# A change to a kernel

A Trainium2 kernel in raw Bass. Each change is traced through the code before it is run; then its result is given, and at the end why.

## The inputs

From the reference program:

~~~python
kernel_name = 'mk_lm_tower_d1_tok_ids512_r4_2d9d74'
~~~

The reference program's inputs, by name, type and shape:

~~~text
x: int32 [16, 256]
L0_tok_conv_w: float32 [128, 8000, 3]
L0_attn_W_qk: float32 [128, 128]
L0_attn_W_v: float32 [128, 128]
L0_attn_b_v: float32 [128]
L0_ffn_Wr: float32 [128, 4]
L0_ffn_br: float32 [4]
L0_ffn_Wgate: float32 [4, 128, 4]
L0_ffn_bgate: float32 [4, 4]
L0_ffn_W1: float32 [16, 128, 512]
L0_ffn_W3: float32 [16, 128, 512]
L0_ffn_W2: float32 [16, 512, 128]
~~~

## The kernel

This version passes the check below. Parts that the changes do not touch are left out, as marked.

~~~python
from contextlib import ExitStack
import concourse.bass as bass
from concourse import mybir
F32 = mybir.dt.float32
F32R = mybir.dt.float32r
BF16 = mybir.dt.bfloat16
I32 = mybir.dt.int32
ALU = mybir.AluOpType
ACT = mybir.ActivationFunctionType
AX = mybir.AxisListType
P = 128
D = 128
TAPS = 3
VOCAB = 8000
BATCHES, SEQ = 16, 256
TOKENS = BATCHES * SEQ
TILES_IN = TOKENS // P
CHUNKS = 8
TC = TILES_IN // CHUNKS
BC = BATCHES // CHUNKS
GROUPS, PER_GROUP = 4, 4
EXPERTS = GROUPS * PER_GROUP
SETS = GROUPS + 1
SLOTS = 4
HID = 512
HK = HID // P
KEEP = 0.9
EPS = 1e-5
SCALE = float(D) ** -0.5
SLOPE = 0.5
MASKED = -3.0e38
REC = D + EXPERTS + 1
REGION = TOKENS + P
TILES = 144
SPARE = TILES - TOKENS * SLOTS // P
SENT_ROWS = EXPERTS * REGION + SPARE * P
RING = 4
AHEAD = TILES - RING
PART = EXPERTS * HID // CHUNKS
PIECES = 2 * PART // 512
LAST_CHUNKS = 8
FRONT = (CHUNKS - 2) // 2
VECTOR_PER_PASS = 2 * (27 + 3 * BC)
def tower_kernel(nc, ids, embedding, w_qk, w_v_t, b_v, w_route, w_gate, b_route, b_gate, w1, w3, w2, out):
    ctx = ExitStack()
    with ctx:
        def sb(name, shape, dt=F32):
            return ctx.enter_context(nc.sbuf_tensor(name, shape, dt))
        def sem(name):
            return ctx.enter_context(nc.semaphore(name))
        bank = [ctx.enter_context(nc.psum_tensor(f"bank{n}", [P, 512], F32)) for n in range(8)]
        sent = nc.dram_tensor("sent", [SENT_ROWS, REC], F32, kind="Internal").ap()
        sums = [nc.dram_tensor(f"sums{n}", [TOKENS + P, D], F32, kind="Internal").ap() for n in range(2)]
        START = -(-nc.sbuf_base // 32) * 32
        WEIGHTS = EXPERTS * HID
        sb("weights_space", [P, 4 * WEIGHTS + TC * P])
        def within(name, floats_in, shape, dt=F32):
            return nc.alloc_sbuf_tensor_at(name, shape, dt, offset=START + 4 * floats_in)
        w_high = [within(f"w{n}_high", i * WEIGHTS, [P, WEIGHTS], F32R) for i, n in enumerate((1, 3))]
        w_low = [within(f"w{n}_low", (2 + i) * WEIGHTS, [P, WEIGHTS], F32R) for i, n in enumerate((1, 3))]
        w_raw = [within(f"w{n}_raw", (2 + i) * WEIGHTS, [P, WEIGHTS]) for i, n in enumerate((1, 3))]
        LATE_FROM = EXPERTS * HID * (CHUNKS - 2) // CHUNKS
        late = [i * WEIGHTS + LATE_FROM for i in range(2)]
        assert 2 * 2 * TC * D == WEIGHTS - LATE_FROM and TC * D + 3 * 2 * SEQ == WEIGHTS - LATE_FROM
        ident = sb("ident", [P, P])
        from_before = sb("from_before", [P, P])
        from_after = sb("from_after", [P, P])
        last_to_first = sb("last_to_first", [P, P])
        first_to_last = sb("first_to_last", [P, P])
        earlier = sb("earlier", [P, P], BF16)
        ones = sb("ones", [P, P], BF16)
# ... lines 72 to 86 left out
        gather_ids = sb("gather_ids", [P, 2, TC], I32)
        taps_of = sb("taps", [P, 2, TC, TAPS * D])
        h_of = within("h", late[0], [P, 2, TC, D])
        stats = sb("stats", [P, 2, TC, 6])
        half_sums = sb("half_sums", [P, 4, 2, TC])
# ... lines 92 to 95 left out
        xn = within("xn", late[1], [P, TC, D])
        xT = within("xT", late[1] + TC * D, [P, 2, SEQ])
        qT = within("qT", late[1] + TC * D + 2 * SEQ, [P, 2, SEQ])
        v = within("v", late[1] + TC * D + 4 * SEQ, [P, 2, SEQ])
        attention_work = sb("attention_work", [P, 3, 2, 3 * P])
        scores, probs, pT = (attention_work[:, n, :, :] for n in range(3))
# ... lines 102 to 108 left out
        NS = TC * SETS
# ... lines 110 to 151 left out
        xsT = within("xsT", 4 * WEIGHTS, [P, 2, 2, P], F32R)
        assert TC == 4 and RING <= TC and 5 * HID + RING * D <= 2 * TC * TAPS * D
        xs = rows_of[:, 0]
        taps_space = taps_of[:, :, :, :].rearrange("p a t n -> p (a t n)")
        gated = taps_space[:, 0:2 * HID].rearrange("p (r n) -> p r n", r=2)
        hid = taps_space[:, 2 * HID:4 * HID].rearrange("p (r n) -> p r n", r=2)
# ... lines 158 to 172 left out
        send_begun = sem("send_begun")
        embedded = sem("embedded")
        h_ready = sem("h_ready")
        stats_ready = sem("stats_ready")
        var_ready = sem("var_ready")
# ... lines 178 to 190 left out
        pv_done = sem("pv_done")
        h1_ready = sem("h1_ready")
        h1_stored = [sem(f"h1_stored{n}") for n in range(2)]
        x2_ready = sem("x2_ready")
# ... lines 195 to 201 left out
        rows_copied = sem("rows_copied")
        rows_ready = sem("rows_ready")
        rows_sent = [sem(f"rows_sent{n}") for n in range(2)]
        vector_step = sem("vector_step")
# ... lines 206 to 221 left out
        down_done = sem("down_done")
        y_ready = sem("y_ready")
        y_free = sem("y_free")
        added = [sem(f"added{n}") for n in range(2)]
# ... lines 226 to 229 left out
        def by_chunk(rows):
            return rows.rearrange("(c p t) n -> c p t n", p=P, c=LAST_CHUNKS)
        def older(c, b, n=BC):
            return c * n + max(b - 1, 0)
        block = ctx.enter_context(nc.Block())
        @block.sync
        def _(sp):
            sp.dma_start(ids_sb[:, :], ids).then_inc(ids_in, 16)
            for par in range(2):
                sp.sem_inc(h1_stored[par], 16)
            for dst, src in (
                (wqk_sb[:, :], w_qk), (wvt_sb[:, :], w_v_t), (bv_sb[:, :], b_v.partition_broadcast(P)),
# ... lines 242 to 254 left out
            with sp.Fori(0, CHUNKS // 2) as i:
                for par in range(2):
                    c = i * 2 + par
                    sp.wait_ge(h1_ready, c * BC + BC)
                    sp.dma_start(sums[0][bass.ds(c * (TC * P), TC * P), :].rearrange("(t p) n -> p t n", p=P),
                                 h1_of[:, par]).then_inc(h1_stored[par], 16)
# ... lines 261 to 272 left out
            def load(t, ring):
                row = sp.value_load(tile_row[0:1, bass.ds(t, 1)], min_val=0, max_val=SENT_ROWS - P)
                sp.dma_start(xs[:, ring, :], sent[bass.ds(row, P), :]).then_inc(xs_in[ring], 16)
# ... lines 276 to 290 left out
        def _(pool):
            steps = [0]
            def step(ins):
                steps[0] += 1
                ins.then_inc(pool_step, 1)
            def settle():
                pool.wait_ge(pool_step, steps[0])
            def gather(par):
                for t in range(TC):
                    nc.gpsimd.indirect_dma_start(
                        out=taps_of[:, par, t, :], out_offset=None, in_=embedding[:, :],
                        in_offset=bass.IndirectOffsetOnAxis(ap=gather_ids[:, par, t:t + 1], axis=0)
                    ).then_inc(gathered[par], 16)
# ... lines 304 to 309 left out
            def next_gather(c, par, embedded_before):
                if embedded_before is not None:
                    pool.wait_ge(embedded, embedded_before)
                pool.tensor_copy(gather_ids[:, par, :], ids_sb[:, bass.ds(c * TC, TC)]).then_inc(gather_ids_ready, 1)
                pool.wait_ge(gather_ids_ready, c)
                pool.sem_inc(gather_begun, 1)
                gather(par)
            for m in (ident, from_before, from_after, last_to_first, first_to_last):
# ... lines 318 to 327 left out
            settle()
            pool.sem_inc(shifts_ready, 1)
            next_gather(1, 1, None)
            step(nc.gpsimd.memset(ones[:, :], 1.0))
# ... lines 332 to 357 left out
            settle()
            pool.sem_inc(constants_ready, 1)
            def next_send(c, par):
                pool.wait_ge(rows_ready, c + 2)
                pool.sem_inc(send_begun, 1)
                send(par)
            next_gather(2, 0, BC)
# ... lines 365 to 368 left out
            for c in range((CHUNKS - 3) // 2 * 2, CHUNKS):
                if c + 3 < CHUNKS:
                    next_gather(c + 3, (c + 3) % 2, (c + 2) * BC)
                next_send(c, c % 2)
            pool.sem_inc(y_free, 2)
            pool.wait_ge(zeros_stored, 32)
            for par in range(2):
                pool.wait_ge(h1_stored[par], 16 * CHUNKS // 2 + 16)
            def add(t, n, added_before):
                pool.wait_ge(y_ready, t + 2)
                if added_before is not None:
                    pool.wait_ge(added[n % 2], added_before)
                pool.sem_inc(y_free, 1)
                nc.gpsimd.indirect_dma_start(
                    out=sums[n % 2][:, :], out_offset=bass.IndirectOffsetOnAxis(ap=add_to[:, n:n + 1], axis=0),
                    in_=y[:, n, :], in_offset=None, compute_op=ALU.add).then_inc(added[n % 2], 16)
# ... lines 385 to 390 left out
                add(TILES - 2 + n, RING - 2 + n, 16 * (TILES // 2 - 1))
        @block.scalar
        def _(act):
            def copy_xT(c, b):
                act.wait_ge(xn_transposed, c * BC + b + 1)
                act.wait_ge(scores_done, older(c, b))
                nc.scalar.copy(xT[:, b % 2, :], bank[2][:, 0:SEQ]).then_inc(xT_ready, 1)
            def copy_qT(c, b):
                act.wait_ge(q_done, c * BC + b + 1)
                nc.scalar.copy(qT[:, b % 2, :], bank[3][:, 0:SEQ]).then_inc(qT_ready, 1)
            def exponentials(c, b):
                act.wait_ge(max_ready, c * BC + b + 1)
                act.wait_ge(probs_transposed, older(c, b))
                act.wait_ge(h1_ready, older(c, b))
                nc.scalar.activation(probs[:, b % 2, 0:P], scores[:, b % 2, 0:P], ACT.Exp,
                                     bias=neg_max[:, b % 2, 0:1], accum_out=row_sum[:, b % 2, 0:1])
                nc.scalar.activation(probs[:, b % 2, P:], scores[:, b % 2, P:], ACT.Exp,
                                     bias=neg_max[:, b % 2, 1:2], accum_out=row_sum[:, b % 2, 1:2]
                                     ).then_inc(probs_ready, 1)
            def copy_pT(c, b):
                act.wait_ge(probs_transposed, c * BC + b + 1)
                act.wait_ge(pv_done, older(c, b))
                nc.scalar.copy(pT[:, b % 2, :], bank[6][:, 0:3 * P]).then_inc(pT_ready, 1)
            def split(c, par, loads, piece):
                if piece == 0:
                    act.wait_ge(weights_in[par], loads)
                n, at = piece % 2, bass.ds(c * PART + piece // 2 * HID, HID)
                nc.scalar.copy(w_high[n][:, at], w_raw[n][:, at]).then_inc(high_ready, 1)
            def embeddings(c, par):
                for b in range(BC):
                    act.wait_ge(embedded, c * BC + b + 1)
                    nc.scalar.copy(h_of[:, par, 2 * b:2 * b + 2, :].rearrange("p t n -> p (t n)"),
                                   bank[b][:, 0:SEQ]).then_inc(h_ready, 1)
            def roots(which, count):
                act.wait_ge(var_ready, count)
                nc.scalar.activation(std[:, which, :], var[:, which, :], ACT.Sqrt, bias=eps[:, 0:1],
                                     scale=0.25).then_inc(std_ready, 1)
            def copies(c, b):
                copy_xT(c, b)
                copy_qT(c, b)
            def attend_and_choose(k, par, loads, b_too):
                if b_too:
                    exponentials(k + 1, 0)
                act.wait_ge(shifted_ready, k + 1)
                nc.scalar.activation(choice[:, :, :], shifted[:, :, :], ACT.Exp).then_inc(choice_ready, 1)
                if b_too:
                    copy_pT(k + 1, 0)
                    exponentials(k + 1, 1)
                    copy_pT(k + 1, 1)
                if loads is not None:
                    for piece in range(PIECES // 2):
                        split(k, par, loads, piece)
            def prepare(k, par, loads, sent_before, a_too, embed_too=True):
                if a_too and embed_too:
                    act.wait_ge(h1_ready, k * BC + BC)
                    embeddings(k + 2, par)
                roots(slice(0, 2) if a_too else slice(1, 2), k + 3)
                if a_too:
                    copies(k + 2, 0)
                act.wait_ge(x2_transposed, k + 2)
                act.wait_ge(logits_done, k + 1)
                nc.scalar.copy(x2T[:, :], bank[0][:, :]).then_inc(x2T_ready, 1)
                if a_too:
                    copies(k + 2, 1)
                if sent_before is not None:
                    act.wait_ge(rows_sent[1 - par], sent_before)
                nc.scalar.copy(rows_of[:, 1 - par, :, 0:D], x2[:, :, :]).then_inc(rows_copied, 1)
                if loads is not None:
                    for piece in range(PIECES // 2, PIECES):
                        split(k, par, loads, piece)
            embeddings(0, 0)
            act.wait_ge(constants_ready, 1)
            roots(slice(0, 1), 1)
            embeddings(1, 1)
            for b in range(BC):
                copies(0, b)
            for b in range(BC):
                exponentials(0, b)
                copy_pT(0, b)
            prepare(-1, 1, None, None, True, embed_too=False)
            per_half = 16 * TC * SLOTS
            attend_and_choose(0, 0, 32, True)
            prepare(0, 0, 32, None, True)
            with act.Fori(0, FRONT - 1) as i:
                for n in range(2):
                    k, par, loads = i * 2 + (n + 1), 1 - n, i * 32 + 32 * (n + 1)
                    attend_and_choose(k, par, loads, True)
                    prepare(k, par, loads, i * per_half + per_half, True)
            attend_and_choose(CHUNKS - 3, 1, 32 * FRONT, True)
            prepare(CHUNKS - 3, 1, 32 * FRONT, FRONT * per_half, True)
            attend_and_choose(CHUNKS - 2, 0, None, True)
            prepare(CHUNKS - 2, 0, None, FRONT * per_half, False)
            attend_and_choose(CHUNKS - 1, 1, None, False)
            act.wait_ge(x2_ready, CHUNKS)
            for par in range(2):
                act.wait_ge(h1_stored[par], 16 * CHUNKS // 2 + 16)
            act.wait_ge(scores_done, CHUNKS * BC)
            act.wait_ge(pv_done, CHUNKS * BC)
            for c in (CHUNKS - 2, CHUNKS - 1):
                for piece in range(PIECES):
                    split(c, c % 2, 16 * CHUNKS, piece)
            def copy_xsT(t, ring):
                act.wait_ge(xs_transposed, t + 1)
                nc.scalar.copy(xsT[:, ring % 2, 0, :], bank[6][:, 0:P]).then_inc(xsT_high, 1)
            def silu(t, ring):
                act.wait_ge(gate_done, t + 1)
                nc.scalar.activation(gated[:, ring % 2, :], bank[ring % 2][:, :], ACT.Silu).then_inc(gated_ready, 1)
            def step(j, n, rest):
                if rest > 1:
                    silu(j + 1, n + 1)
                act.wait_ge(low_transposed, j + 1)
                nc.scalar.copy(hidT[:, 0:HID // 2], bank[4][:, 0:HID // 2]).then_inc(hidT_low, 1)
                if rest > 2:
                    copy_xsT(j + 2, n + 2)
            copy_xsT(0, 0)
            copy_xsT(1, 1)
            silu(0, 0)
            with act.Fori(0, AHEAD // RING) as i:
                for n in range(RING):
                    step(i * RING + n, n, RING)
            for n in range(RING):
                step(AHEAD + n, n, RING - n)
            for c in range(LAST_CHUNKS):
                act.wait_ge(out_ready, c + 1)
                act.dma_start(by_chunk(out.rearrange("b s n -> (b s) n"))[c], sum_parts[0][:, c]).then_inc(out_stored, 16)
            act.wait_ge(out_stored, 16 * LAST_CHUNKS)
        @block.vector
        def _(dve):
            steps = [0]
            before = [0]
            def link(ins):
                steps[0] += 1
                ins.then_inc(vector_step, 1)
                dve.wait_ge(vector_step, before[0] + steps[0])
            def cells(ap, shape):
                return ap.broadcast_to(shape)
            tt, ts, stt = nc.vector.tensor_tensor, nc.vector.tensor_scalar, nc.vector.scalar_tensor_tensor
            def values_and_scores(c, b):
                dve.wait_ge(v_done, c * BC + b + 1)
                dve.wait_ge(pv_done, older(c, b))
                tt(v[:, b % 2, :].rearrange("p (t n) -> p t n", t=2),
                   bank[5][:, 0:SEQ].rearrange("p (t n) -> p t n", t=2),
                   cells(bv_sb[:, :].unsqueeze(1), [P, 2, D]), ALU.add).then_inc(v_ready, 1)
                dve.wait_ge(scores_done, c * BC + b + 1)
                dve.wait_ge(probs_ready, older(c, b))
                link(stt(scores[:, b % 2, :], bank[4][:, 0:3 * P], SCALE, position_bias[:, :],
                         ALU.mult, ALU.add))
                nc.vector.tensor_reduce(neg_max[:, b % 2, 0:1], scores[:, b % 2, 0:P], AX.X, ALU.max, negate=True)
                nc.vector.tensor_reduce(neg_max[:, b % 2, 1:2], scores[:, b % 2, P:], AX.X, ALU.max,
                                        negate=True).then_inc(max_ready, 1)
            def residual(c, par, b, stored):
                h, h1 = h_of[:, par], h1_of[:, par]
                if b == 0 and stored is not None:
                    dve.wait_ge(h1_stored[par], stored + 16)
                dve.wait_ge(probs_ready, c * BC + b + 1)
                link(nc.vector.reciprocal(row_inv[:, b % 2, :], row_sum[:, b % 2, :]))
                dve.wait_ge(pv_done, c * BC + b + 1)
                for t in range(2):
                    last = stt(h1[:, 2 * b + t, :], bank[7][:, t * D:(t + 1) * D], row_inv[:, b % 2, t:t + 1],
                               h[:, 2 * b + t, :], ALU.mult, ALU.add)
                link(last)
                for t in range(2):
                    last = nc.vector.bn_stats(stats[:, 1, 2 * b + t, :], h1[:, 2 * b + t, :])
                last.then_inc(h1_ready, 1)
            def moments(which):
                summed, apart, squares, square = (half_sums[:, n, which, :] for n in range(4))
                of = stats[:, which]
                tt(summed, of[:, :, :, 1], of[:, :, :, 4], ALU.add)
                tt(apart, of[:, :, :, 1], of[:, :, :, 4], ALU.subtract)
                link(tt(squares, of[:, :, :, 2], of[:, :, :, 5], ALU.add))
                ts(mean[:, which, :], summed, 0.5, None, ALU.mult)
                link(tt(square, apart, apart, ALU.mult))
                stt(var[:, which, :], squares, 4.0 / D, square, ALU.mult, ALU.add).then_inc(var_ready, 1)
            all4 = [P, NS, PER_GROUP]
            def shifted_logits(c):
                dve.wait_ge(logits_done, c + 1)
                link(tt(logits[:, :, :].rearrange("p (t g) e -> p t (g e)", g=SETS),
                        bank[3][:, 0:TC * SETS * PER_GROUP].rearrange("p (t n) -> p t n", t=TC),
                        cells(router_b[:, :].unsqueeze(1), [P, TC, SETS * PER_GROUP]), ALU.add))
                link(nc.vector.tensor_reduce(set_max[:, :], logits[:, :, :], AX.X, ALU.max))
                tt(shifted[:, :, :], logits[:, :, :], cells(set_max[:, :].unsqueeze(2), all4),
                   ALU.subtract).then_inc(shifted_ready, 1)
            def softmaxes(c):
                dve.wait_ge(choice_ready, c + 1)
                link(nc.vector.tensor_reduce(set_sum[:, :], choice[:, :, :], AX.X, ALU.add))
                link(nc.vector.reciprocal(set_inv[:, :], set_sum[:, :]))
                link(tt(choice[:, :, :], choice[:, :, :], cells(set_inv[:, :].unsqueeze(2), all4), ALU.mult))
            def pair(n):
                return beats[:, :, n:n + 1]
            slots = slot[:, :, :, :].rearrange("p t g e -> p t (g e)")
            def choose():
                for i, at in ((0, 0), (1, 3), (2, 5)):
                    n = PER_GROUP - 1 - i
                    last = tt(beats[:, :, at:at + n], cells(choice[:, :, i:i + 1], [P, NS, n]),
                              choice[:, :, i + 1:], ALU.is_ge)
                link(last)
                tt(part[:, :, 0:1], pair(0), pair(1), ALU.add)
                tt(part[:, :, 1:2], pair(3), pair(4), ALU.add)
                tt(part[:, :, 2:3], pair(1), pair(3), ALU.add)
                link(tt(part[:, :, 3:4], pair(2), pair(4), ALU.add))
                tt(rank[:, :, 0:1], part[:, :, 0:1], pair(2), ALU.add)
                stt(rank[:, :, 1:2], pair(0), 2.0, part[:, :, 1:2], ALU.add, ALU.subtract)
                stt(rank[:, :, 2:3], part[:, :, 2:3], 1.0, pair(5), ALU.add, ALU.subtract)
                link(tt(rank[:, :, 3:4], part[:, :, 3:4], pair(5), ALU.add))
                link(ts(rank[:, :, 0:1], rank[:, :, 0:1], -1.0, 3.0, ALU.mult, ALU.add))
                ts(far[:, :, :], rank[:, :, :], 2.0, 8.0, ALU.is_ge, ALU.mult)
                ts(is_first[:, :, :], rank[:, :, :], 0.0, None, ALU.is_equal)
                link(ts(is_second[:, :, :], rank[:, :, :], 1.0, None, ALU.is_equal))
                far_of = far[:, :, :].rearrange("p (t g) e -> p t g e", g=SETS)
                rank_of = rank[:, :, :].rearrange("p (t g) e -> p t g e", g=SETS)
                stt(group_slot[:, :, :], rank_of[:, :, GROUPS, :], 2.0, far_of[:, :, GROUPS, :], ALU.mult, ALU.add)
                link(tt(slot[:, :, :, :], rank_of[:, :, 0:GROUPS, :], far_of[:, :, 0:GROUPS, :], ALU.add))
                link(tt(slot[:, :, :, :], slot[:, :, :, :],
                        cells(group_slot[:, :, :].unsqueeze(3), [P, TC, GROUPS, PER_GROUP]), ALU.add))
                ts(chosen[:, :, :], slots, float(SLOTS), None, ALU.is_lt).then_inc(chosen_ready, 1)
            def weigh_first():
                tt(part[:, :, :], choice[:, :, :], is_first[:, :, :], ALU.mult)
                link(tt(shifted[:, :, :], choice[:, :, :], is_second[:, :, :], ALU.mult))
                nc.vector.tensor_reduce(p_first[:, :], part[:, :, :], AX.X, ALU.add)
                link(nc.vector.tensor_reduce(p_second[:, :], shifted[:, :, :], AX.X, ALU.add))
                link(tt(both[:, :], p_first[:, :], p_second[:, :], ALU.add))
                link(stt(kept[:, :], both[:, :], KEEP, p_second[:, :], ALU.is_le, ALU.mult))
            def weigh_last(c, par):
                tt(shifted[:, :, :], is_second[:, :, :], cells(kept[:, :].unsqueeze(2), all4), ALU.mult)
                link(stt(kept_sum[:, :], kept[:, :], 1e-9, p_first[:, :], ALU.add, ALU.add))
                tt(part[:, :, :], part[:, :, :], shifted[:, :, :], ALU.add)
                link(nc.vector.reciprocal(kept_inv[:, :], kept_sum[:, :]))
                shares = share[:, :, :, :].rearrange("p t g e -> p (t g) e")
                link(tt(shares, part[:, :, :], cells(kept_inv[:, :].unsqueeze(2), all4), ALU.mult))
                link(ts(group_share[:, :, :], share[:, :, GROUPS, :], float(GROUPS) ** -0.5, None, ALU.mult))
                dve.wait_ge(rows_copied, c + 1)
                tt(rows_of[:, par, :, D:D + EXPERTS].rearrange("p t (g e) -> p t g e", g=GROUPS),
                   share[:, :, 0:GROUPS, :],
                   cells(group_share[:, :, :].unsqueeze(3), [P, TC, GROUPS, PER_GROUP]), ALU.mult)
                nc.vector.tensor_copy(rows_of[:, par, :, REC - 1], token_number[:, bass.ds(c * TC, TC)])
            def locate(c, par):
                dve.wait_ge(places_done, c + 1)
                link(tt(place[:, :, :], bank[6][:, 0:TC * EXPERTS].rearrange("p (t e) -> p t e", t=TC),
                        cells(next_row[:, :].unsqueeze(1), [P, TC, EXPERTS]), ALU.add))
                tt(next_row[:, :], next_row[:, :], bank[6][:, TC * EXPERTS:(TC + 1) * EXPERTS], ALU.add)
                for s in range(SLOTS):
                    last = stt(place_of[:, s], slots, float(s), place[:, :, :], ALU.is_equal, ALU.mult)
                link(last)
                link(nc.vector.tensor_reduce(place_in[:, :, :], place_of[:, :, :, :], AX.X, ALU.add))
                nc.vector.tensor_copy(send_to_of[:, par], place_in[:, :, :]).then_inc(rows_ready, 1)
            def split(c, number, piece):
                n, at = piece % 2, bass.ds(c * PART + piece // 2 * HID, HID)
                dve.wait_ge(high_ready, number * PIECES + (piece + 1))
                tt(w_low[n][:, at], w_raw[n][:, at], w_high[n][:, at].bitcast(F32),
                   ALU.subtract).then_inc(low_ready, 1)
            def embedding_stats(c, par):
                for b in range(BC):
                    dve.wait_ge(h_ready, c * BC + b + 1)
                    for t in (2 * b, 2 * b + 1):
                        last = nc.vector.bn_stats(stats[:, 0, t, :], h_of[:, par, t, :])
                return last
            def normalised(out, which, of, t):
                return ts(out[:, t, :], of[:, t, :], mean[:, which, t:t + 1], rstd[:, which, t:t + 1],
                          ALU.subtract, ALU.mult)
            def normalise(c, par):
                dve.wait_ge(xn_transposed, c * BC)
                for t in range(TC):
                    last = normalised(xn, 0, h_of[:, par], t)
                    if t % 2:
                        last.then_inc(xn_ready, 1)
            def normalise_again(c, par):
                dve.wait_ge(x2_transposed, c)
                dve.wait_ge(rows_copied, c)
                for t in range(TC):
                    last = normalised(x2, 1, h1_of[:, par], t)
                last.then_inc(x2_ready, 1)
            def attend_and_choose(k, par, stored, b_too):
                shifted_logits(k)
                softmaxes(k)
                if b_too:
                    residual(k + 1, 1 - par, 0, stored)
                choose()
                if b_too:
                    residual(k + 1, 1 - par, 1, None)
            def prepare(k, par, a_too, routed, splits):
                if a_too:
                    link(embedding_stats(k + 2, par))
                else:
                    dve.wait_ge(h1_ready, k * BC + 2 * BC)
                moments(slice(0, 2) if a_too else slice(1, 2))
                if routed:
                    weigh_first()
                if splits:
                    for piece in range(PIECES // 2):
                        split(k, k, piece)
                dve.wait_ge(std_ready, k + 3)
                which = slice(0, 2) if a_too else slice(1, 2)
                link(nc.vector.reciprocal(rstd[:, which, :], std[:, which, :]))
                if a_too:
                    normalise(k + 2, par)
                normalise_again(k + 1, 1 - par)
                if routed:
                    weigh_last(k, par)
                if a_too:
                    values_and_scores(k + 2, 0)
                if routed:
                    locate(k, par)
                if a_too:
                    values_and_scores(k + 2, 1)
                if splits:
                    for piece in range(PIECES // 2, PIECES):
                        split(k, k, piece)
            dve.sem_inc(rows_ready, 1)
            dve.sem_inc(y_ready, 1)
            link(embedding_stats(0, 0))
            moments(slice(0, 1))
            dve.wait_ge(std_ready, 1)
            link(nc.vector.reciprocal(rstd[:, 0, :], std[:, 0, :]))
            normalise(0, 0)
            dve.wait_ge(constants_ready, 1)
            dve.wait_ge(front_weights_in, 16 * 7)
            for b in range(BC):
                values_and_scores(0, b)
            for b in range(BC):
                residual(0, 0, b, None)
            prepare(-1, 1, True, False, False)
            counted = steps[0]
            with dve.Fori(0, FRONT) as i:
                before[0], steps[0] = i * VECTOR_PER_PASS + counted, 0
                for par in range(2):
                    attend_and_choose(i * 2 + par, par, (i + par) * 16, True)
                    prepare(i * 2 + par, par, True, True, True)
            assert steps[0] == VECTOR_PER_PASS, steps[0]
            before[0], steps[0] = counted + FRONT * VECTOR_PER_PASS, 0
            attend_and_choose(CHUNKS - 2, 0, FRONT * 16, True)
            prepare(CHUNKS - 2, 0, False, True, False)
            attend_and_choose(CHUNKS - 1, 1, None, False)
            weigh_first()
            weigh_last(CHUNKS - 1, 1)
            locate(CHUNKS - 1, 1)
            by_tile = [1, TILES, EXPERTS]
            nc.vector.tensor_copy(pad_start[:, :], next_row[0:1, :]).then_inc(regions_ready, 1)
            link(tt(count[:, :], next_row[0:1, :], region_start[0:1, :], ALU.subtract))
            link(ts(count_i[:, :], count[:, :], float(P - 1), None, ALU.add))
            link(ts(tiles_i[:, :], count_i[:, :], P.bit_length() - 1, None, ALU.logical_shift_right))
            link(nc.vector.tensor_copy(tiles_of[:, :], tiles_i[:, :]))
            link(nc.vector.tensor_tensor_scan(tiles_to[:, :], ones_row[:, :], tiles_of[:, :], 0.0,
                                              ALU.mult, ALU.add))
            link(tt(passed[:, :, :], cells(tiles_to[:, :].unsqueeze(1), by_tile),
                    cells(tile_number[:, :].unsqueeze(2), by_tile), ALU.is_le))
            link(nc.vector.tensor_reduce(tile_expert[:, :], passed[:, :, :], AX.X, ALU.add))
            link(tt(passed[:, :, :], passed[:, :, :], cells(tiles_of[:, :].unsqueeze(1), by_tile), ALU.mult))
            link(nc.vector.tensor_reduce(tiles_before[:, :], passed[:, :, :], AX.X, ALU.add))
            tt(tile_in_region[:, :], tile_number[:, :], tiles_before[:, :], ALU.subtract)
            link(ts(tile_region[:, :], tile_expert[:, :], float(REGION), None, ALU.mult))
            stt(tile_row[:, :], tile_in_region[:, :], float(P), tile_region[:, :], ALU.mult, ALU.add)
            ts(tile_column[:, :], tile_expert[:, :], float(EXPERTS - 1), float(D), ALU.min, ALU.add)
            ts(tile_weights[:, :], tile_expert[:, :], float(EXPERTS - 1), float(HID), ALU.min,
               ALU.mult).then_inc(table_ready, 1)
            for c in (CHUNKS - 2, CHUNKS - 1):
                for piece in range(PIECES):
                    split(c, c, piece)
            def low_of_xs(t, n):
                dve.wait_ge(xsT_high, t + 1)
                tt(xsT[:, n % 2, 1, :], bank[6][:, 0:P], xsT[:, n % 2, 0, :].bitcast(F32),
                   ALU.subtract).then_inc(xsT_low, 1)
            def column_of(t):
                return dve.value_load(tile_column[0:1, bass.ds(t, 1)], min_val=D, max_val=D + EXPERTS - 1)
            def hidden_begin(t, n):
                dve.wait_ge(xs_in[n % RING], (t + 1 - (n % RING)) * (16 // RING) + (16 - 16 // RING))
                dve.wait_ge(y_free, t + 1)
                nc.vector.tensor_copy(add_to[:, n % RING:n % RING + 1], xs[:, n % RING, REC - 1:])
            def hidden(t, n, column):
                dve.wait_ge(up_done, t + 1)
                dve.wait_ge(gated_ready, t + 1)
                stt(hid[:, n % 2, :], gated[:, n % 2, :], xs[:, n % RING, bass.ds(column, 1)], bank[2 + n % 2][:, :],
                    ALU.mult, ALU.mult).then_inc(hid_ready, 1)
            def step(j, n, rest):
# ... lines 764 to 773 left out
                dve.wait_ge(down_done, j + 1)
                nc.vector.tensor_copy(y[:, n, :], bank[7][:, 0:D]).then_inc(y_ready, 1)
            dve.wait_ge(table_ready, 1)
            low_of_xs(0, 0)
# ... lines 778 to 790 left out
        def _(pe):
            mm = nc.tensor.matmul
            pe.wait_ge(shifts_ready, 1)
            def embed(taps, b):
                to = bank[b]
                whole = to[:, 0:SEQ].rearrange("p (t n) -> p t n", t=2)
                first, second = to[:, 0:D], to[:, D:SEQ]
                pair = taps[:, 2 * b:2 * b + 2, :]
                mm(whole, from_before[:, :], pair[:, :, 0:D], start=True, stop=False)
                mm(second, last_to_first[:, :], taps[:, 2 * b, 0:D], start=False, stop=False)
                mm(whole, ident[:, :], pair[:, :, D:2 * D], start=False, stop=False)
                mm(whole, from_after[:, :], pair[:, :, 2 * D:3 * D], start=False, stop=False)
                mm(first, first_to_last[:, :], taps[:, 2 * b + 1, 2 * D:3 * D],
                   start=False, stop=True).then_inc(embedded, 1)
            def to_scores(c, b, logits_before=None):
                pe.wait_ge(xn_ready, c * BC + b + 1)
                pe.wait_ge(xT_ready, c * BC + b)
                for t in range(2):
                    last = nc.tensor.transpose(bank[2][:, t * P:(t + 1) * P], xn[:, 2 * b + t, :], ident[:, :])
                last.then_inc(xn_transposed, 1)
                pe.wait_ge(xT_ready, c * BC + b + 1)
                pe.wait_ge(qT_ready, c * BC + b)
                if b == 0 and logits_before is not None:
                    pe.wait_ge(shifted_ready, logits_before)
                mm(bank[3][:, 0:SEQ], wqk_sb[:, :], xT[:, b % 2, :], start=True, stop=True).then_inc(q_done, 1)
                pe.wait_ge(v_ready, c * BC + b)
                for t in range(2):
                    last = mm(bank[5][:, t * D:(t + 1) * D], xT[:, b % 2, t * P:(t + 1) * P],
                              wvt_sb[:, :], start=True, stop=True)
                last.then_inc(v_done, 1)
                pe.wait_ge(qT_ready, c * BC + b + 1)
                pe.wait_ge(max_ready, c * BC + b)
                mm(bank[4][:, 0:P], qT[:, b % 2, 0:P], xT[:, b % 2, 0:P], start=True, stop=True)
                mm(bank[4][:, P:3 * P], qT[:, b % 2, P:], xT[:, b % 2, :],
                   start=True, stop=True).then_inc(scores_done, 1)
            def attend(c, b, places_before=None):
                pe.wait_ge(probs_ready, c * BC + b + 1)
                pe.wait_ge(pT_ready, c * BC + b)
                if b == 0 and places_before is not None:
                    pe.wait_ge(rows_ready, places_before + 1)
                for n in range(3):
                    last = nc.tensor.transpose(bank[6][:, n * P:(n + 1) * P], probs[:, b % 2, n * P:(n + 1) * P],
                                               ident[:, :])
                last.then_inc(probs_transposed, 1)
                pe.wait_ge(pT_ready, c * BC + b + 1)
                pe.wait_ge(v_ready, c * BC + b + 1)
                pe.wait_ge(h1_ready, c * BC + b)
                mm(bank[7][:, 0:D], pT[:, b % 2, 0:P], v[:, b % 2, 0:D], start=True, stop=True)
                mm(bank[7][:, D:SEQ], pT[:, b % 2, P:2 * P], v[:, b % 2, 0:D], start=True, stop=False)
                mm(bank[7][:, D:SEQ], pT[:, b % 2, 2 * P:], v[:, b % 2, D:],
                   start=False, stop=True).then_inc(pv_done, 1)
            def transpose_x2(k, embedded_before):
                pe.wait_ge(x2_ready, k + 1)
                pe.wait_ge(h_ready, embedded_before)
                for t in range(TC):
                    last = nc.tensor.transpose(bank[0][:, t * P:(t + 1) * P], x2[:, t, :], ident[:, :])
                last.then_inc(x2_transposed, 1)
            def route(k, queries_before):
                pe.wait_ge(qT_ready, queries_before)
                pe.wait_ge(x2T_ready, k + 1)
                wide = SETS * PER_GROUP
                for t in range(TC):
                    last = mm(bank[3][:, t * wide:(t + 1) * wide], x2T[:, t * P:(t + 1) * P], router_w[:, :],
                              start=True, stop=True)
                last.then_inc(logits_done, 1)
            def count_places(k, probs_before):
                pe.wait_ge(chosen_ready, k + 1)
                pe.wait_ge(pT_ready, probs_before)
                n = TC * EXPERTS
                mm(bank[6][:, 0:n], earlier[:, :], chosen[:, :, :].rearrange("p t e -> p (t e)"),
                   start=True, stop=False)
                for t in range(TC - 1):
                    mm(bank[6][:, (t + 1) * EXPERTS:n].rearrange("p (t e) -> p t e", e=EXPERTS), ones[:, :],
                       chosen[:, t:t + 1, :].broadcast_to([P, TC - 1 - t, EXPERTS]),
                       start=False, stop=(t == TC - 2))
                for t in range(TC):
                    last = mm(bank[6][:, n:n + EXPERTS], ones[:, :], chosen[:, t, :], start=(t == 0),
                              stop=(t == TC - 1))
                last.then_inc(places_done, 1)
            def embed_chunk(par, through):
                pe.wait_ge(gathered[par], through)
                for b in range(BC):
                    embed(taps_of[:, par], b)
            def attend_and_choose(k, b_too):
                if b_too:
                    attend(k + 1, 0, k)
                    attend(k + 1, 1)
            def prepare(k, par, gathered_through, a_too, routed, through):
                if gathered_through is not None:
                    embed_chunk(par, gathered_through)
                if routed:
                    count_places(k, k * BC + 2 * BC)
                if a_too:
                    to_scores(k + 2, 0, k + 1)
                transpose_x2(k + 1, through)
                if a_too:
                    to_scores(k + 2, 1)
                route(k + 1, through)
            embed_chunk(0, 16 * TC)
            pe.wait_ge(h_ready, BC)
            embed_chunk(1, 16 * TC)
            pe.wait_ge(front_weights_in, 16 * 7)
            pe.wait_ge(constants_ready, 1)
            for b in range(BC):
                to_scores(0, b)
            for b in range(BC):
                attend(0, b)
            prepare(-1, 1, None, True, False, 2 * BC)
            with pe.Fori(0, FRONT) as i:
                for par in range(2):
                    k = i * 2 + par
                    attend_and_choose(k, True)
                    prepare(k, par, i * (16 * TC) + 2 * (16 * TC), True, True, k * BC + 3 * BC)
            attend_and_choose(CHUNKS - 2, True)
            prepare(CHUNKS - 2, 0, None, False, True, CHUNKS * BC)
            count_places(CHUNKS - 1, CHUNKS * BC)
            pe.wait_ge(table_ready, 1)
            pe.wait_ge(low_ready, CHUNKS * PIECES)
            pe.wait_ge(w2_in, 16 * CHUNKS)
            most = (EXPERTS - 1) * HID
            carried = [pe.alloc_register(f"weights_at{n}") for n in range(2)]
            def weights_at(t):
                return pe.value_load(tile_weights[0:1, bass.ds(t, 1)], min_val=0, max_val=most)
            def carry(t, n):
                pe.reg_load(carried[n], tile_weights[0:1, bass.ds(t, 1)])
            def transpose_xs(t, n):
                pe.wait_ge(xs_in[n % RING], (t + 1 - (n % RING)) * (16 // RING) + (16 - 16 // RING))
                nc.tensor.transpose(bank[6][:, 0:P], xs[:, n % RING, 0:D],
                                    ident[:, :]).then_inc(xs_transposed, 1)
            def product(to, n, which, at):
                high, low = w_high[which][:, bass.ds(at, HID)], w_low[which][:, bass.ds(at, HID)]
                mm(to, xsT[:, n % 2, 0, :], high, start=True, stop=False)
                mm(to, xsT[:, n % 2, 0, :], low, start=False, stop=False)
                return mm(to, xsT[:, n % 2, 1, :], high, start=False, stop=True)
            def gate(t, n, at):
                pe.wait_ge(xsT_low, t + 1)
                product(bank[n % 2][:, :], n, 0, at).then_inc(gate_done, 1)
            def up(n, at):
                product(bank[2 + n % 2][:, :], n, 1, at).then_inc(up_done, 1)
            def step(j, n, at, rest):
                if rest > 1:
                    gate(j + 1, n + 1, at[n + 1])
                pe.wait_ge(hid_ready, j + 1)
# ... lines 934 to 948 left out
                for k in range(HK):
                    if k == 0:
                        pe.wait_ge(hidT_low, j + 1)
                        pe.wait_ge(y_ready, j + 1)
                    elif k == HK // 2:
                        pe.wait_ge(hidT_high, j + 1)
# ... lines 955 to 965 left out
            def taken():
                return [pe.snap(r, min_val=0, max_val=most) for r in carried]
# ... lines 968 to 974 left out
def kernel(x, L0_tok_conv_w, L0_attn_W_qk, L0_attn_W_v, L0_attn_b_v, L0_ffn_Wr, L0_ffn_br, L0_ffn_Wgate,
# ... lines 976 to 980 left out
    arrays = {
        "ids": lay(np.asarray(x).reshape(TILES_IN, P).T),
        "embedding": lay(np.asarray(L0_tok_conv_w).transpose(1, 2, 0).reshape(VOCAB, TAPS * D)),
        "w_qk": lay(L0_attn_W_qk),
        "w_v_t": lay(np.asarray(L0_attn_W_v).T),
# ... lines 986 to 993 left out
    }
    nc = bacc.Bacc("TRN2", target_bir_lowering=False, num_devices=1)
    args = [nc.dram_tensor(name, a.shape, mybir.dt.from_np(a.dtype), kind="ExternalInput").ap()
            for name, a in arrays.items()]
    out = nc.dram_tensor("out", [BATCHES, SEQ, D], F32, kind="ExternalOutput").ap()
# ... lines 999 to 1001 left out
~~~

## The check

Each version is built for the chip and then run in the instruction-level simulator with its race detector on. The run must end, and the outputs must be finite and agree with the reference within bounds. A version can fail by a data race, a semaphore race, a deadlock, NaN or inf, wrong values, a read of memory that it has not written, or a refusal by the build. The simulator fills memory that was never written with NaN and refuses most reads of bytes that still belong to an earlier tile. The race detector takes semaphore waits and drains, with what follows from them, as order. Queue order serves between TensorE's matmuls and transposes, except in the row-tile case below; on another engine it does not order a compute instruction's write after an earlier compute instruction's read, whatever the distance. It also counts as data races, when nothing orders them, two engines on one PSUM bank and 32-partition quadrant, reads included; two matmuls from different row tiles of one tiling mode into one bank and quadrant; and two Pool instructions in which different Q7 cores both read or both write the same 16 partitions, the cores being counted from each operand's start partition. A wait on an engine's compute instruction covers its earlier compute instructions. Most reads of SBUF or PSUM bytes last written under another tensor's name are refused, padding included.

## Change 1, to the kernel above

~~~diff
--- before.py
+++ after.py
@@ -40,7 +40,7 @@
 PIECES = 2 * PART // 512
 LAST_CHUNKS = 8
 FRONT = (CHUNKS - 2) // 2
-VECTOR_PER_PASS = 2 * (27 + 3 * BC)
+VECTOR_PER_PASS = 2 * (26 + 3 * BC)
 def tower_kernel(nc, ids, embedding, w_qk, w_v_t, b_v, w_route, w_gate, b_route, b_gate, w1, w3, w2, out):
     ctx = ExitStack()
     with ctx:
@@ -416,11 +416,10 @@
                     act.wait_ge(weights_in[par], loads)
                 n, at = piece % 2, bass.ds(c * PART + piece // 2 * HID, HID)
                 nc.scalar.copy(w_high[n][:, at], w_raw[n][:, at]).then_inc(high_ready, 1)
-            def embeddings(c, par):
-                for b in range(BC):
-                    act.wait_ge(embedded, c * BC + b + 1)
-                    nc.scalar.copy(h_of[:, par, 2 * b:2 * b + 2, :].rearrange("p t n -> p (t n)"),
-                                   bank[b][:, 0:SEQ]).then_inc(h_ready, 1)
+            def embedding(c, par, b):
+                act.wait_ge(embedded, c * BC + b + 1)
+                nc.scalar.copy(h_of[:, par, 2 * b:2 * b + 2, :].rearrange("p t n -> p (t n)"),
+                               bank[b][:, 0:SEQ]).then_inc(h_ready, 1)
             def roots(which, count):
                 act.wait_ge(var_ready, count)
                 nc.scalar.activation(std[:, which, :], var[:, which, :], ACT.Sqrt, bias=eps[:, 0:1],
@@ -428,22 +427,27 @@
             def copies(c, b):
                 copy_xT(c, b)
                 copy_qT(c, b)
-            def attend_and_choose(k, par, loads, b_too):
+            def attend_and_choose(k, par, loads, a_too, b_too):
+                if loads is not None:
+                    for piece in range(PIECES // 2):
+                        split(k, par, loads, piece)
                 if b_too:
                     exponentials(k + 1, 0)
+                if a_too:
+                    act.wait_ge(h1_ready, k * BC + BC)
+                    embedding(k + 2, par, 0)
                 act.wait_ge(shifted_ready, k + 1)
                 nc.scalar.activation(choice[:, :, :], shifted[:, :, :], ACT.Exp).then_inc(choice_ready, 1)
                 if b_too:
                     copy_pT(k + 1, 0)
                     exponentials(k + 1, 1)
+                    if a_too:
+                        embedding(k + 2, par, 1)
                     copy_pT(k + 1, 1)
                 if loads is not None:
-                    for piece in range(PIECES // 2):
+                    for piece in range(PIECES // 2, PIECES):
                         split(k, par, loads, piece)
-            def prepare(k, par, loads, sent_before, a_too, embed_too=True):
-                if a_too and embed_too:
-                    act.wait_ge(h1_ready, k * BC + BC)
-                    embeddings(k + 2, par)
+            def prepare(k, par, sent_before, a_too):
                 roots(slice(0, 2) if a_too else slice(1, 2), k + 3)
                 if a_too:
                     copies(k + 2, 0)
@@ -455,32 +459,31 @@
                 if sent_before is not None:
                     act.wait_ge(rows_sent[1 - par], sent_before)
                 nc.scalar.copy(rows_of[:, 1 - par, :, 0:D], x2[:, :, :]).then_inc(rows_copied, 1)
-                if loads is not None:
-                    for piece in range(PIECES // 2, PIECES):
-                        split(k, par, loads, piece)
-            embeddings(0, 0)
+            for b in range(BC):
+                embedding(0, 0, b)
             act.wait_ge(constants_ready, 1)
             roots(slice(0, 1), 1)
-            embeddings(1, 1)
+            for b in range(BC):
+                embedding(1, 1, b)
             for b in range(BC):
                 copies(0, b)
             for b in range(BC):
                 exponentials(0, b)
                 copy_pT(0, b)
-            prepare(-1, 1, None, None, True, embed_too=False)
+            prepare(-1, 1, None, True)
             per_half = 16 * TC * SLOTS
-            attend_and_choose(0, 0, 32, True)
-            prepare(0, 0, 32, None, True)
+            attend_and_choose(0, 0, 32, True, True)
+            prepare(0, 0, None, True)
             with act.Fori(0, FRONT - 1) as i:
                 for n in range(2):
-                    k, par, loads = i * 2 + (n + 1), 1 - n, i * 32 + 32 * (n + 1)
-                    attend_and_choose(k, par, loads, True)
-                    prepare(k, par, loads, i * per_half + per_half, True)
-            attend_and_choose(CHUNKS - 3, 1, 32 * FRONT, True)
-            prepare(CHUNKS - 3, 1, 32 * FRONT, FRONT * per_half, True)
-            attend_and_choose(CHUNKS - 2, 0, None, True)
-            prepare(CHUNKS - 2, 0, None, FRONT * per_half, False)
-            attend_and_choose(CHUNKS - 1, 1, None, False)
+                    k, par = i * 2 + (n + 1), 1 - n
+                    attend_and_choose(k, par, i * 32 + 32 * (n + 1), True, True)
+                    prepare(k, par, i * per_half + per_half, True)
+            attend_and_choose(CHUNKS - 3, 1, 32 * FRONT, True, True)
+            prepare(CHUNKS - 3, 1, FRONT * per_half, True)
+            attend_and_choose(CHUNKS - 2, 0, None, False, True)
+            prepare(CHUNKS - 2, 0, FRONT * per_half, False)
+            attend_and_choose(CHUNKS - 1, 1, None, False, False)
             act.wait_ge(x2_ready, CHUNKS)
             for par in range(2):
                 act.wait_ge(h1_stored[par], 16 * CHUNKS // 2 + 16)
@@ -659,25 +662,23 @@
                 for t in range(TC):
                     last = normalised(x2, 1, h1_of[:, par], t)
                 last.then_inc(x2_ready, 1)
-            def attend_and_choose(k, par, stored, b_too):
+            def attend_and_choose(k, par, stored, a_too, b_too):
                 shifted_logits(k)
                 softmaxes(k)
+                if a_too:
+                    split(k, k, 0)
                 if b_too:
                     residual(k + 1, 1 - par, 0, stored)
                 choose()
+                if a_too:
+                    embedding_stats(k + 2, par)
                 if b_too:
                     residual(k + 1, 1 - par, 1, None)
-            def prepare(k, par, a_too, routed, splits):
-                if a_too:
-                    link(embedding_stats(k + 2, par))
-                else:
-                    dve.wait_ge(h1_ready, k * BC + 2 * BC)
+            def prepare(k, par, a_too, routed):
+                dve.wait_ge(h1_ready, k * BC + 2 * BC)
                 moments(slice(0, 2) if a_too else slice(1, 2))
                 if routed:
                     weigh_first()
-                if splits:
-                    for piece in range(PIECES // 2):
-                        split(k, k, piece)
                 dve.wait_ge(std_ready, k + 3)
                 which = slice(0, 2) if a_too else slice(1, 2)
                 link(nc.vector.reciprocal(rstd[:, which, :], std[:, which, :]))
@@ -687,16 +688,16 @@
                 if routed:
                     weigh_last(k, par)
                 if a_too:
+                    if routed:
+                        for piece in range(1, PIECES - 1):
+                            split(k, k, piece)
                     values_and_scores(k + 2, 0)
                 if routed:
                     locate(k, par)
                 if a_too:
                     values_and_scores(k + 2, 1)
-                if splits:
-                    for piece in range(PIECES // 2, PIECES):
-                        split(k, k, piece)
-            dve.sem_inc(rows_ready, 1)
-            dve.sem_inc(y_ready, 1)
+                    if routed:
+                        split(k, k, PIECES - 1)
             link(embedding_stats(0, 0))
             moments(slice(0, 1))
             dve.wait_ge(std_ready, 1)
@@ -706,20 +707,21 @@
             dve.wait_ge(front_weights_in, 16 * 7)
             for b in range(BC):
                 values_and_scores(0, b)
+            embedding_stats(1, 1)
             for b in range(BC):
                 residual(0, 0, b, None)
-            prepare(-1, 1, True, False, False)
+            prepare(-1, 1, True, False)
             counted = steps[0]
             with dve.Fori(0, FRONT) as i:
                 before[0], steps[0] = i * VECTOR_PER_PASS + counted, 0
                 for par in range(2):
-                    attend_and_choose(i * 2 + par, par, (i + par) * 16, True)
-                    prepare(i * 2 + par, par, True, True, True)
+                    attend_and_choose(i * 2 + par, par, (i + par) * 16, True, True)
+                    prepare(i * 2 + par, par, True, True)
             assert steps[0] == VECTOR_PER_PASS, steps[0]
             before[0], steps[0] = counted + FRONT * VECTOR_PER_PASS, 0
-            attend_and_choose(CHUNKS - 2, 0, FRONT * 16, True)
-            prepare(CHUNKS - 2, 0, False, True, False)
-            attend_and_choose(CHUNKS - 1, 1, None, False)
+            attend_and_choose(CHUNKS - 2, 0, FRONT * 16, False, True)
+            prepare(CHUNKS - 2, 0, False, True)
+            attend_and_choose(CHUNKS - 1, 1, None, False, False)
             weigh_first()
             weigh_last(CHUNKS - 1, 1)
             locate(CHUNKS - 1, 1)
@@ -867,17 +869,19 @@
                     last = mm(bank[6][:, n:n + EXPERTS], ones[:, :], chosen[:, t, :], start=(t == 0),
                               stop=(t == TC - 1))
                 last.then_inc(places_done, 1)
-            def embed_chunk(par, through):
+            def embed_first(par, through):
                 pe.wait_ge(gathered[par], through)
-                for b in range(BC):
-                    embed(taps_of[:, par], b)
-            def attend_and_choose(k, b_too):
+                embed(taps_of[:, par], 0)
+            def attend_and_choose(k, par, gathered_through, b_too):
+                if gathered_through is not None:
+                    embed_first(par, gathered_through)
                 if b_too:
                     attend(k + 1, 0, k)
+                if gathered_through is not None:
+                    embed(taps_of[:, par], 1)
+                if b_too:
                     attend(k + 1, 1)
-            def prepare(k, par, gathered_through, a_too, routed, through):
-                if gathered_through is not None:
-                    embed_chunk(par, gathered_through)
+            def prepare(k, a_too, routed, through):
                 if routed:
                     count_places(k, k * BC + 2 * BC)
                 if a_too:
@@ -886,23 +890,25 @@
                 if a_too:
                     to_scores(k + 2, 1)
                 route(k + 1, through)
-            embed_chunk(0, 16 * TC)
+            embed_first(0, 16 * TC)
+            embed(taps_of[:, 0], 1)
             pe.wait_ge(h_ready, BC)
-            embed_chunk(1, 16 * TC)
+            embed_first(1, 16 * TC)
+            embed(taps_of[:, 1], 1)
             pe.wait_ge(front_weights_in, 16 * 7)
             pe.wait_ge(constants_ready, 1)
             for b in range(BC):
                 to_scores(0, b)
             for b in range(BC):
                 attend(0, b)
-            prepare(-1, 1, None, True, False, 2 * BC)
+            prepare(-1, True, False, 2 * BC)
             with pe.Fori(0, FRONT) as i:
                 for par in range(2):
                     k = i * 2 + par
-                    attend_and_choose(k, True)
-                    prepare(k, par, i * (16 * TC) + 2 * (16 * TC), True, True, k * BC + 3 * BC)
-            attend_and_choose(CHUNKS - 2, True)
-            prepare(CHUNKS - 2, 0, None, False, True, CHUNKS * BC)
+                    attend_and_choose(k, par, i * (16 * TC) + 2 * (16 * TC), True)
+                    prepare(k, True, True, k * BC + 3 * BC)
+            attend_and_choose(CHUNKS - 2, 0, None, True)
+            prepare(CHUNKS - 2, False, True, CHUNKS * BC)
             count_places(CHUNKS - 1, CHUNKS * BC)
             pe.wait_ge(table_ready, 1)
             pe.wait_ge(low_ready, CHUNKS * PIECES)
~~~

### Trace

1. The hunks in order.
 - `VECTOR_PER_PASS` goes from 2*(27+3*BC) to 2*(26+3*BC).
 - ScalarE `embeddings(c, par)` becomes `embedding(c, par, b)`; banks 0/1, `h_of`, `embedded`, `h_ready`.
 - ScalarE `attend_and_choose` takes `a_too`, holds all eight `split` pieces, and does the embedding copies of chunk k+2; `prepare` loses both.
 - The ScalarE call sites follow.
 - VectorE `attend_and_choose` gains `split(k, k, 0)` and an unlinked `embedding_stats(k + 2, par)`; `prepare` now always waits on `h1_ready`.
 - VectorE splits 1 to 7 move around `values_and_scores`; the same hunk deletes `dve.sem_inc(rows_ready, 1)` and `dve.sem_inc(y_ready, 1)`.
 - VectorE call sites follow, with `embedding_stats(1, 1)` before `residual(0, 0, ...)`.
 - TensorE `embed_chunk` is divided into `embed_first` and a later `embed`, both now in `attend_and_choose`; call sites follow.

2. Does the link count match the constant? Per half pass: `shifted_logits` 2, `softmaxes` 3, `choose` 7, `weigh_first` 4, `weigh_last` 4, `locate` 3, `moments` 2, `rstd` reciprocal 1, which is 26. The two `residual` calls give 4 and the two `values_and_scores` calls 2, which is 3*BC = 6. The deleted `link(embedding_stats(...))` was the 27th. The assert holds.

3. Does the new name `embedding` hide the DRAM argument that `gather` reads? It is defined inside the scalar block's `_`, so it is local there. `gather` sits in the Pool block's function and keeps the outer `embedding`. No fault.

4. Unlinked `embedding_stats(1, 1)`: who orders its writes of `stats[:, 0]`?
 - The earlier reader is `moments(slice(0, 1))`, whose three readers of `stats` end with `link(tt(squares, ...))`; the wait there covers the two before it. The overwrite is therefore ordered.
 - The later reader is `moments` in `prepare(-1)`, after `dve.wait_ge(h1_ready, k * BC + 2 * BC)`, which is 2. The increment comes from the last `bn_stats` of `residual(0, 0, 1)`, issued after `embedding_stats(1, 1)`, and a wait on an engine's compute instruction covers its earlier compute instructions. Ordered.

5. TensorE for k = 0: is bank 0 free for `embed_first(0, 128)`? The previous writer is `transpose_x2(0, 4)` in `prepare(-1)`, read by ScalarE's copy to `x2T`. `route(0, 4)` waited on `x2T_ready` at 1 on TensorE before this point. Bank 1 was last read by the embedding copy of chunk 1, b = 1, and `transpose_x2` waited on `h_ready` at 4. Both banks are free.

6. `h_of[:, 0]` rewritten by ScalarE `embedding(2, 0, 0)`: it waits on `h1_ready` at 0*2+2 = 2, after both residuals of chunk 0 read it. The normalise reads of chunk 0 precede them on VectorE and are covered by the same wait. Ordered.

7. The removed initial credits: which waits go with them?
 - `rows_ready` in the printed lines is incremented by the deleted `sem_inc` and by `locate`'s `nc.vector.tensor_copy(send_to_of[:, par], ...).then_inc(rows_ready, 1)`, once per chunk.
 - It is waited on by TensorE in `attend`: `pe.wait_ge(rows_ready, places_before + 1)`, and by Pool: `pool.wait_ge(rows_ready, c + 2)`. Neither line appears in the diff, so both keep an offset that assumed the credit.
 - `y_ready` likewise is waited on as `t + 2` by Pool's `add` and `j + 1` by TensorE's `step`, while `nc.vector.tensor_copy(y[:, n, :], ...)` increments it once per tile.

8. First trip of TensorE's loop, i = 0, par = 0, k = 0: `attend_and_choose(0, 0, 128, True)`.
 - `embed_first` waits on `gathered[0]` at 128, met by Pool's `next_gather(2, 0, BC)` once `embedded` has reached 2.
 - Then `attend(1, 0, 0)` runs: `probs_ready` at 3, `pT_ready` at 2, and, as b == 0 and `places_before` is 0, `rows_ready` at 1.
 - Before the change the credit made this 1 at once. Now it must come from a `locate`.

9. Could a `locate` have run by then? `prepare(-1, 1, True, False)` has `routed` false, so it calls none. The first is `locate(0, 0)` in `prepare(0, 0, True, True)` on VectorE. It begins with `dve.wait_ge(places_done, 1)`. `places_done` is raised by `count_places(0, 4)`, which TensorE issues in `prepare(0, ...)`, after the `attend(1, 0, 0)` that is waiting. TensorE's instructions behind the wait are not reached.

10. The other engines at that point, to see whether anything breaks the cycle.
 - VectorE: `shifted_logits(0)` and `softmaxes(0)` pass, `split(0, 0, 0)` passes on `high_ready` at 1, and `residual(1, 1, 0, 0)` passes `probs_ready` at 3 but stops at `dve.wait_ge(pv_done, 3)`. `pv_done` stands at 2 and TensorE cannot raise it.
 - ScalarE: four splits, `exponentials(1, 0)`, `embedding(2, 0, 0)` with `embedded` at 5, the `choice` activation, then `copy_pT(1, 0)` waiting on `probs_transposed` at 3, which stands at 2.
 - Pool: `next_send(0, ...)` would want `rows_ready` at 2.
 TensorE waits on VectorE, which waits on TensorE. No timing avoids it.

11. A second check independent of that cycle: `locate` runs for chunks 0 to 7, eight increments. Pool's `next_send(7, 1)` waits on `rows_ready` at 9, so it could never be met either. The last `add`, t = 143, waits on `y_ready` at 145 with only 144 copies.

12. Left-out lines (parts of Pool, the kernel entry, `send`, `step`) could hide another increment of these semaphores. The printed waits were satisfied by credit plus `locate` counts exactly, 1+8 = 9 and 1+144 = 145, and the diff touches no left-out line that would restore the credit.

13. Is something met earlier than the hang? Before TensorE's wait, the moved accesses are those of steps 4 to 6, plus VectorE's `split(0, 0, 0)` behind `high_ready`. ScalarE's first four splits write `w_high` slices of chunk 0 after `weights_in[0]` at 32. Each is ordered by a printed wait.

14. Weighing: the deletion of the `rows_ready` credit stops TensorE at k = 0 on every schedule, with VectorE and ScalarE stopped behind it. The later shortfalls are never reached. The forecast is a deadlock in the first loop trip.

Verdict before the run: it deadlocks (chance of passing: 3 in 100).

### Result

The version deadlocked.

~~~text
DeadlockException: Deadlock detected!
simulate(): machine quiescent with 13 timeline(s) still parked — deadlock:
  Core 0: PE waits for DVE, DVE waits for PE.
  The program has branches, so an instruction said to be still to come may never run.
  Core 0: PE is stuck at I-2864 (Matmult, kernel.py:834): rows_ready (Sem145) is 0 and must be >= 1. DVE I-1933 (TensorCopy, kernel.py:638) would add 1, but comes 115 instructions after I-1731, where DVE is stuck; 3 more instructions would add to it.
  Core 0: DVE is stuck at I-1731 (TensorScalarPtr, kernel.py:552): pv_done (Sem132) is 2 and must be >= 3. PE I-2872 (Matmult, kernel.py:842) would add 1, but comes 6 instructions after I-2864, where PE is stuck; 5 more instructions would add to it.
  Core 0: ACT is stuck at I-1166 (EventSemaphore, just before kernel.py:413): probs_transposed (Sem130) is 2 and must be >= 3. PE I-2866 (Matmult, kernel.py:834) would add 1, but comes 2 instructions after I-2864, where PE is stuck; 5 more instructions wou
~~~

## Trying a fix

Steps 7 to 9 found this fault: TensorE is stuck with `rows_ready` at 0 needing 1, VectorE with `pv_done` at 2 needing 3, ScalarE with `probs_transposed` at 2 needing 3. The repair restores the deleted `rows_ready` credit, and the `y_ready` credit of step 11.

~~~diff
--- before.py
+++ after.py
@@ -699,4 +699,6 @@
                     if routed:
                         split(k, k, PIECES - 1)
+            dve.sem_inc(rows_ready, 1)
+            dve.sem_inc(y_ready, 1)
             link(embedding_stats(0, 0))
             moments(slice(0, 1))
~~~

The credits make `rows_ready` 1 before `attend(1, 0, 0)`, and bring the totals to 9 and 145, which the last waits of Pool need. No linked step is added, so the count of 26 + 3*BC stands. The risk is a second fault behind the hang: the reordered embeddings, splits and unlinked `embedding_stats` in the loop and its tail. Their printed waits appear to order bank 0, bank 1, `h_of` and `stats`, which weighs for a pass. Chance of passing: 82 in 100.

The patched version passed the check.

The run confirms that the restored credits cure the fault and that the reordering behind it passes; the patched version was not run on a chip. It gives up only the deletion of the two lines. The `y_ready` line was not tested alone. By the printed code, lowering the offsets of all the waits on both semaphores by one would be another mend; it was not run. The try names "Steps 7 to 9", but the `pv_done` and `probs_transposed` stalls are in step 10.

## Why change 1 failed

A wait offset by one on a semaphore that starts at 0 needs its starting increment, or an increment from work that is not queued behind the wait. The rule comes from the code's arithmetic. Before the change the two `dve.sem_inc` lines, ahead of VectorE's first linked step, supplied that count. A chip would hang too: the Trainium skill's page on debugging hangs names unsatisfiable semaphore waits as a cause of a kernel hang.

The trace in hindsight. Steps 7 to 10 decided it.

Step 1 is false in "all eight `split` pieces" and "splits 1 to 7": PART is 16*512/8 = 1024, so PIECES is 2*1024/512 = 4, and the moved VectorE pieces are 1 to 3. Step 10's "four splits" and step 13's "first four splits" should be two, PIECES // 2. The cycle does not depend on them.

Step 11's later shortfalls were never reached in the failing run; the patched version lacks them. Its tile-copy count, and step 12, lean on the partly left-out `step`. Step 12 also misnames the 144 in 1+144: they are the tile copies into `y`, not `locate` counts. The result settles step 12's doubt for `rows_ready`: no unseen line had added to it by then.

To carry over. When a change deletes a semaphore's starting increment, find every wait on that semaphore and recount its first trip: a wait offset by that credit may now depend on an instruction queued behind it.
